# A change to a kernel

A Trainium2 kernel in Tile for eight cores. Each change is traced through the code before it is run; then its result is given, and at the end why.

## The inputs

From the reference program:

~~~python
kernel_name = 'mk_recurrent_d2_jaxref_r8_69b37c'
~~~

The reference program's inputs, by name, type and shape, before any split over the cores:

~~~text
L0_attn_x: bfloat16 [8, 512, 128]
L0_attn_Wq: bfloat16 [128, 128]
L0_attn_bq: bfloat16 [128]
L0_attn_Wk: bfloat16 [128, 128]
L0_attn_bk: bfloat16 [128]
L0_attn_Wv: bfloat16 [128, 128]
L0_attn_bv: bfloat16 [128]
L0_ffn_gate: bfloat16 [128, 8]
L0_ffn_W1: bfloat16 [8, 128, 256]
L0_ffn_b1: bfloat16 [8, 256]
L0_ffn_W2: bfloat16 [8, 256, 128]
L0_ffn_b2: bfloat16 [8, 128]
L1_attn_norm_w: bfloat16 [128]
L1_attn_in_proj_w: bfloat16 [512, 128]
L1_attn_conv_w: bfloat16 [256, 4]
L1_attn_conv_b: bfloat16 [256]
L1_attn_x_proj_w: bfloat16 [40, 256]
L1_attn_dt_proj_w: bfloat16 [256, 8]
L1_attn_dt_proj_b: bfloat16 [256]
L1_attn_A_log: bfloat16 [256, 16]
L1_attn_D: bfloat16 [256]
L1_attn_out_proj_w: bfloat16 [128, 256]
L1_ffn_centroids: bfloat16 [8, 128]
L1_ffn_gamma: bfloat16 [8, 128]
L1_ffn_beta: bfloat16 [8, 128]
L1_ffn_W1: bfloat16 [8, 512, 128]
L1_ffn_b1: bfloat16 [8, 512]
L1_ffn_W2: bfloat16 [8, 128, 512]
L1_ffn_b2: bfloat16 [8, 128]
~~~

## The kernel

This version passes the check below. Lines that stand in the diff are not repeated here, as marked.

~~~python
import concourse.bass as bass
from concourse import mybir
from concourse.masks import make_identity
from contextlib import ExitStack
F32 = mybir.dt.float32
BF = mybir.dt.bfloat16
HF = mybir.dt.float16
AF = mybir.ActivationFunctionType
OP = mybir.AluOpType
AX = mybir.AxisListType
EPS = 1e-5
NEG = -1.0e30
T, D, TB = 512, 128, 4
E0, H0 = 8, 256
E1, F1 = 8, 512
DI, NS = 256, 16
def input_shard_spec():
    return {"L0_attn_x": (("core_a", "core_b", "hbm"), None, None)}
def kernel(tc, ins, outs):
    nc = tc.nc
    V, S, G, PE, SP = nc.vector, nc.scalar, nc.gpsimd, nc.tensor, nc.sync
    out = outs[0]
    with ExitStack() as ctx:
        cst = ctx.enter_context(tc.tile_pool(name="cst", bufs=1))
# ... lines 25 to 36 stand in the diff
        def con(shape, dt, name):
# ... lines 38 to 55 stand in the diff
            t = con([128, n], BF, name)
            eng.memset(t[:], 0.0)
            return t
# ... lines 59 to 114 stand in the diff
                V.bn_stats(st[:, k, :], src[:, t, :])
            for k, t in enumerate(tbs):
# ... lines 117 to 160 stand in the diff
            lg = sb([128, TB, 8], F32, "lg")
            V.tensor_tensor(lg[:], plg[:, 32:40].unsqueeze(1).to_broadcast([128, TB, 8]), b3(mv0[:, :, 0]), op=OP.mult)
            V.tensor_tensor(lg[:], plg[:, 0:32].rearrange("p (t e) -> p t e", e=8), lg[:], op=OP.subtract)
            m1 = sb([128, TB], F32, "m1")
            V.tensor_reduce(m1[:], lg[:], axis=AX.X, op=OP.max)
            dl = sb([128, TB, 8], F32, "dl")
            V.tensor_tensor(dl[:], lg[:], b3(m1[:]), op=OP.subtract)
            V.tensor_tensor(dl[:], dl[:], b3(r0[:]), op=OP.mult)
            ex0 = sb([128, TB, 8], F32, "ex0")
            S.activation(ex0[:], dl[:], AF.Exp)
            eq = sb([128, TB, 8], F32, "eq")
            V.tensor_scalar(eq[:], dl[:], 0.0, NEG, op0=OP.is_ge, op1=OP.mult)
            V.tensor_tensor(eq[:], eq[:], dl[:], op=OP.add)
            m2 = sb([128, TB], F32, "m2")
            V.tensor_reduce(m2[:], eq[:], axis=AX.X, op=OP.max)
            mk = sb([128, TB, 8], F32, "mk")
            V.tensor_tensor(mk[:], dl[:], b3(m2[:]), op=OP.is_ge)
            yield
            V.tensor_tensor(mk[:], mk[:], ex0[:], op=OP.mult)
            ssum = sb([128, TB], F32, "ssum")
            V.tensor_reduce(ssum[:], mk[:], axis=AX.X, op=OP.add)
            zsum = sb([128, TB], F32, "zsum")
            V.tensor_reduce(zsum[:], ex0[:], axis=AX.X, op=OP.add)
            V.scalar_tensor_tensor(ssum[:], zsum[:], 1e-12, ssum[:], op0=OP.mult, op1=OP.max)
            V.reciprocal(ssum[:], ssum[:])
            V.tensor_tensor(wgt[:], mk[:], b3(ssum[:]), op=OP.mult)
            V.tensor_copy(wgp[:, :, 0:8], wgt[:])
            yield
# ... lines 189 to 318 stand in the diff
        for i in range(2):
            for k in range(4):
                G.tensor_scalar(cdg[:, i, k, :], idb[:], cw32[:, i, k:k + 1], 1.0, op0=OP.mult, op1=OP.mult)
        ddg = con([128, 2, 128], HF, "ddg")
        for i in range(2):
            G.tensor_scalar(ddg[:, i, :], idb[:], vcol[:, 19 + i:20 + i], 0.5, op0=OP.mult, op1=OP.mult)
        cvw = con([128, 2, 4, 128], HF, "cvw")
        zw, wot = con([128, 2, 128], HF, "zw"), con([128, 2, 128], HF, "wot")
        xpt = con([128, 2, 128], HF, "xpt")
        dtpt = con([128, DI], BF, "dtpt")
        cgt = con([128, 24], F32, "cgt")
        centh = con([128, 8], BF, "centh")
        wdt = con([128, 2, DI], HF, "wdt")
        dtpp = con([128, 2, 128], BF, "dtpp")
        G.memset(dtpp[:], 0.0)
        G.tensor_copy(dtpp[:, :, 0:8], dtp[:])
        xpz = con([128, DI], BF, "xpz")
        G.memset(xpz[:], 0.0)
        G.tensor_copy(xpz[0:8, :], xpn[0:8, :])
        G.memset(xpt[:], 0.0)
        def prep1():
            for i in range(2):
                p = ps("pcw")
                mm(p[:], winp[:, i, :], cdg[:, i, :, :].rearrange("p k d -> p (k d)"))
                S.mul(cvw[:, i, :, :].rearrange("p k d -> p (k d)"), p[:], vcol[:, 16:17])
        def prep2():
            p = ps("pzw")
            for i in range(2):
                mm(p[:, i * 128:(i + 1) * 128], winp[:, 2 + i, :], idb[:])
                mm(p[:, 256 + i * 128:384 + i * 128], wout[:, i * 128:(i + 1) * 128], idb[:])
            S.mul(zw[:].rearrange("p i d -> p (i d)"), p[:, 0:256], vcol[:, 16:17])
            S.mul(wot[:].rearrange("p i d -> p (i d)"), p[:, 256:512], 0.5)
            p = ps("pxp")
            for i in range(2):
                mm(p[:, i * 128:(i + 1) * 128], xpn[:, i * 128:(i + 1) * 128], idb[:])
                mm(p[:, 256 + i * 128:384 + i * 128], dtpp[:, i, :], idb[:])
            S.copy(dtpt[:], p[:, 256:512])
            S.mul(xpt[:, :, 0:40], p[:, 0:256].rearrange("p (i d) -> p i d", d=128)[:, :, 0:40], 0.5)
        def prep3():
            p = ps("pwd")
# ... lines 359 to 387 stand in the diff
        G.memset(bet8[:], 0.0)
# ... lines 389 to 396 stand in the diff
                mm(p[:], cvw[:, i, k, :], hnt[:, 1 + k:1 + k + T], k == 0, False)
            mm(p[:], cbr[:, i * 128:(i + 1) * 128], ones[:], False, True)
# ... lines 399 to 415 stand in the diff
        pdt, cls = [], []
        for i in range(2):
            p = ps("pdt")
            for j in range(2):
                mm(p[:], wdt[:, j, i * 128:(i + 1) * 128], xi[:, j, :], j == 0, j == 1)
            pdt.append(p)
        pc = ps("pc")
        for i in range(2):
            mm(pc[:], xpt[:, i, :], xi[:, i, :], i == 0, i == 1)
        pbt = ps("pbt")
        for t in range(TB):
            for i in range(2):
                mm(pbt[:, t * 16:(t + 1) * 16], xi[:, i, t * 128:(t + 1) * 128], xpt[:, i, 8:24], i == 0, i == 1)
        for i in range(2):
            cl = rot.tile([128, T], F32, name="cl", tag="th")
            V.tensor_scalar(cl[:], pdt[i][:], vcol[:, 17 + i:18 + i], 40.0, op0=OP.add, op1=OP.min)
            S.activation(cl[:], cl[:], AF.Exp)
            S.activation(cl[:], cl[:], AF.Ln, bias=1.0)
            cls.append(cl)
            if i == 0:
                csb = sb([128, T], HF, "csb")
                S.copy(csb[0:40, :], pc[0:40, :])
                cdr = nc.dram_tensor("cdr", [NS, T], HF)
                SP.dma_start(out=cdr[:, :], in_=csb[24:40, :])
                crep = sb([128, NS, T], HF, "crep")
                for q in range(8):
# ... lines 442 to 447 stand in the diff
        bd = sb([128, 8, TB, 128, 2], HF, "bd", "big")
        def mk_bd(sp):
            V.tensor_tensor(bd[:, sp, :, :, :], id2[:].unsqueeze(1).to_broadcast([128, TB, 128, 2]),
                            bt[:, :, 2 * sp:2 * sp + 2].unsqueeze(2).to_broadcast([128, TB, 128, 2]), op=OP.mult)
        def delta(i):
            V.scalar_tensor_tensor(dlt[:, i, :], pdt[i][:], vcol[:, 17 + i:18 + i], cls[i][:], op0=OP.add, op1=OP.max)
            V.scalar_tensor_tensor(du[:, i, :], dlt[:, i, :], 0.5, xi[:, i, :], op0=OP.mult, op1=OP.mult)
            p2 = ps("pdu")
            for t in range(TB):
                mm(p2[:, t * 128:(t + 1) * 128], du[:, i, t * 128:(t + 1) * 128], idh[:])
            S.copy(dut[:, :, i * 128:(i + 1) * 128], p2[:].rearrange("p (t d) -> p t d", d=128))
        mk_bd(0)
        delta(0)
        mk_bd(1)
        delta(1)
# ... lines 463 to 494 stand in the diff
            V.tensor_reduce(mx[:], sc, axis=AX.X, op=OP.max)
            V.tensor_tensor(ohp[:, :, 0:8], sc, b3(mx[:]), op=OP.is_ge)
            yield
            p = ps("poh")
            for t in range(TB):
                mm(p[:, t * 128:(t + 1) * 128], ohp[:, t, :], idh[:])
            oht = sb([128, T], HF, "oht")
            S.copy(oht[:].rearrange("p (c b) -> p b c", b=TB), p[:].rearrange("p (b c) -> p b c", b=TB))
            mdr = nc.dram_tensor("mdr", [E1, T], HF)
            SP.dma_start(out=mdr[:, :], in_=oht[0:8, :])
# ... lines 505 to 513 stand in the diff
            V.tensor_scalar(al[:], al[:], 1.0, None, op0=OP.add)
            V.reciprocal(al[:], al[:])
            am = sb([128, TB, 8], F32, "am")
            V.tensor_tensor(am[:], ohp[:, :, 0:8], b3(al[:]), op=OP.mult)
            V.tensor_copy(amp[:, :, 0:8], am[:])
            yield
            p = ps("pam")
            for t in range(TB):
                mm(p[:, t * 128:(t + 1) * 128], amp[:, t, :], idh[:])
            amT = sb([128, T], HF, "amT")
            S.copy(amT[:], p[:])
            yield
            p = ps("pb1")
            for e in range(E1):
                mm(p[:], bet8[:, e, :], w11t[:, 0, e * F1:(e + 1) * F1], e == 0, False)
            mm(p[:], idb[:], b11[:], False, True)
            S.copy(b1f[:], p[:])
            yield
            xm = sb([128, E1, T], HF, "xm")
            for e in range(E1):
                V.tensor_tensor(xm[:, e, :], hnt[:, 4:T + 4], mrep[:, e, :], op=OP.mult)
                yield
            a1 = sb([128, 4, T], HF, "a1")
            for f in range(4):
                p = ps("pu1")
                for e in range(E1):
                    mm(p[:], w11g[:, e, f * 128:(f + 1) * 128], xm[:, e, :], e == 0, False)
                    if e == 3:
                        yield
                mm(p[:], b1f[:, f * 128:(f + 1) * 128], oht[:], False, True)
                S.activation(a1[:, f, :], p[:], AF.Relu)
                yield
            acc = ps("pffn", "acc")
            a1r = a1[:].rearrange("p f (c b) -> p f b c", b=TB)
            pend = []
            def flush():
                while pend:
                    t, hf, yw = pend.pop(0)
                    sl = slice(t * 128, (t + 1) * 128)
                    for e4 in range(4):
                        mm(acc[:, sl], idh[:], yw[:, e4, :], False, hf == 1 and e4 == 3)
            for t in range(TB):
                sl = slice(t * 128, (t + 1) * 128)
                mm(acc[:, sl], amT[:, sl], b21[:], t == 0, False)
                mm(acc[:, sl], idh[:], xn1[:, t, :], False, False)
                for hf in range(2):
                    p = ps("py1")
                    for f in range(4):
                        mm(p[:], a1r[:, f, t, :], w21t[:, f, hf * 512:(hf + 1) * 512], f == 0, f == 3)
                    flush()
                    yw = rot.tile([128, 4, 128], HF, name="yw")
                    for e4 in range(4):
                        S.mul(yw[:, e4, :], p[:, e4 * 128:(e4 + 1) * 128], am[:, t, hf * 4 + e4:hf * 4 + e4 + 1])
                    pend.append((t, hf, yw))
                    yield
            flush()
            yield
            c40 = con([128, 1], F32, "c40")
            G.memset(c40[:], 40.0)
            sg = sb([128, T], F32, "sg")
            S.activation(sg[:], acc[:], AF.Relu, bias=c40[:])
            S.activation(sg[:], sg[:], AF.Exp, scale=-1.0, bias=c40[:])
            yield
            S.activation(sg[:], sg[:], AF.Ln, bias=1.0)
            S.activation(sg[:], sg[:], AF.Exp, scale=-1.0)
            yield
            g1 = sb([128, T], F32, "g1")
            V.tensor_tensor(g1[:], acc[:], sg[:], op=OP.mult)
# ... lines 582 to 589 stand in the diff
        pbs, das, hs, hcs = {}, {}, {}, {}
        py = {}
        def stage_b(u):
            i, s = divmod(u, NS)
            da = rot.tile([128, T], F32, name="da", bufs=5)
            S.activation(da[:], dlt[:, i, :], AF.Exp, scale=nega[:, i, s:s + 1])
            pb = ps("pb", "pb")
            for t in range(TB):
                mm(pb[:, t * 128:(t + 1) * 128], dut[:, t, i * 128:(i + 1) * 128], bd[:, s // 2, t, :, s % 2])
            das[u], pbs[u] = da, pb
        def stage_s(u):
            i, s = divmod(u, NS)
            if s == 0:
                py[i] = ps("py", "acc")
                mm(py[i][:], ddg[:, i, :], xi[:, i, :], True, False)
            h = rot.tile([128, T], HF, name="h", bufs=8)
            V.tensor_tensor_scan(h[:], das.pop(u)[:], pbs.pop(u)[:], 0.0, op0=OP.mult, op1=OP.add)
            hc = rot.tile([128, T], HF, name="hc", bufs=5)
            (V if u in DVE_C else G).tensor_tensor(hc[:], h[:], crep[:, s, :], op=OP.mult)
            hcs[u] = hc
        yz_done = {}
        def stage_y(u):
            i, s = divmod(u, NS)
            mm(py[i][:], idh[:], hcs.pop(u)[:], False, s == NS - 1)
        LAG = 3
        stage_b(0)
        stage_b(1)
        po = None
        for u in range(N + LAG):
            if u < N:
                stage_s(u)
                if u % 2 == 0 and u // 2 + 2 < 8:
                    mk_bd(u // 2 + 2)
            if u + 2 < N:
                stage_b(u + 2)
            if u - LAG >= 0:
                stage_y(u - LAG)
                if u - LAG == NS - 1:
                    V.tensor_tensor(yz[:, 0, :], py[0][:], zs[:, 0, :], op=OP.mult)
            if u >= 1:
                next(bg, None)
            if 8 <= u:
                next(bg, None)
        for _ in bg:
            pass
        V.tensor_tensor(yz[:, 1, :], py[1][:], zs[:, 1, :], op=OP.mult)
        po = ps("po", "acc")
# ... lines 637 to 643 stand in the diff
        mine = sb([128, T], BF, "mine")
        for k in range(2):
            cs = slice(k * 256, (k + 1) * 256)
            V.tensor_tensor(x2[:, cs], po[:, cs], M["g1"][:, cs], op=OP.mult)
            V.tensor_tensor(mine[:, cs], x2[:, cs], x1f[:, cs], op=OP.add)
        every = sb([128, 8, T], BF, "every")
        with tc.collective(replica_groups=[list(range(8))], shared_outs=[every[:]], sems=1) as cc:
            (recv,) = cc.sems
            cc.remote_dma_broadcast_einops(every[:], mine[:], remote_sem=recv, repeat="R p f -> S p R f")
            cc.wait_inc(recv, 16, acquire=[every[:]])
        SP.dma_start(out=out[:, :, :].rearrange("r (p t) d -> p r (t d)", t=TB), in_=every[:])
~~~

## The check

Each version is built for the chip and then run in the instruction-level simulator with its race detector on. The run must end, and the outputs must be finite and agree with the reference within bounds. A version can fail by a data race, a semaphore race, a deadlock, NaN or inf, wrong values, a read of memory that it has not written, or a refusal by the build. The simulator fills memory that was never written with NaN and refuses most reads of bytes that still belong to an earlier tile. Tile gives a tile its slot at its first write; tiles of one tag take their slots in the order in which the code first writes them, while other ready work may be reordered; a deadlock over slots is found when the kernel is built.

## Change 1, to the kernel above

~~~diff
--- before.py
+++ after.py
@@ -25,12 +25,12 @@
         wk = ctx.enter_context(tc.tile_pool(name="wk", bufs=1))
         rot = ctx.enter_context(tc.tile_pool(name="rot", bufs=4))
         pp = ctx.enter_context(tc.tile_pool(name="pp", bufs=1, space=bass.MemoryType.PSUM))
-        flip = [0]
+        flip, solo = [0], [False]
         def ps(name, tag=None, shape=(128, 512), dt=F32):
             if tag is None:
                 flip[0] += 1
-                tag = ("pa", "pa", "pa", "pb", "pb")[flip[0] % 5]
-            bufs = {"pa": 3, "pb": 2, "acc": 3}[tag]
+                tag = "pa" if solo[0] or flip[0] % 2 else "pb"
+            bufs = {"pa": 3, "pb": 3, "acc": 2}[tag]
             return pp.tile(list(shape), dt, name=name, tag=tag, bufs=bufs)
         def sb(shape, dt, name, tag=None):
             return wk.tile(shape, dt, name=name, tag=tag or name)
@@ -38,18 +38,8 @@
             return cst.tile(shape, dt, name=name)
         def mm(o, a, b, start=True, stop=True):
             PE.matmul(o, lhsT=a, rhs=b, start=start, stop=stop, skip_group_check=True)
+        ctx.enter_context(tc.manual_schedule())
         S.preload_act_table_set("exp_and_others")
-        xb = sb([128, TB, D], BF, "xb")
-        SP.dma_start(out=xb[:], in_=ins["L0_attn_x"][0, :, :].rearrange("(p tb) d -> p tb d", tb=TB))
-        gateb, wq, wkk, wv = con([128, E0], BF, "gateb"), con([128, 128], BF, "wq"), con([128, 128], BF, "wkk"), con([128, 128], BF, "wv")
-        bqc = con([128, 1], BF, "bqc")
-        S.dma_start(out=gateb[:], in_=ins["L0_ffn_gate"][:, :])
-        S.dma_start(out=wq[:], in_=ins["L0_attn_Wq"][:, :])
-        S.dma_start(out=wkk[:], in_=ins["L0_attn_Wk"][:, :])
-        S.dma_start(out=wv[:], in_=ins["L0_attn_Wv"][:, :])
-        w10 = con([128, E0, H0], BF, "w10")
-        for q in range(2):
-            SP.dma_start(out=w10[:, q * 4:q * 4 + 4, :], in_=ins["L0_ffn_W1"][q * 4:q * 4 + 4, :, :].rearrange("e d h -> d e h"))
         wrm = con([128, T], BF, "wrm")
         V.memset(wrm[:], 0.0)
         def zpad(n, name, eng=V):
@@ -59,56 +49,66 @@
         vecs = zpad(128, "vecs")
         b20 = zpad(128, "b20")
         bvr = zpad(128, "bvr")
-        S.dma_start(out=bqc[:], in_=ins["L0_attn_bq"][:].rearrange("(h o) -> h o", o=1))
-        S.dma_start(out=vecs[0:16, :], in_=ins["L0_ffn_b1"][:, :].rearrange("e (j h) -> (e j) h", h=128))
-        ones = con([128, T], BF, "ones")
-        V.memset(ones[:], 1.0)
         idb = con([128, 128], BF, "idb")
         make_identity(nc, idb[:])
+        cgb = zpad(128, "cgb")
+        xpn = zpad(DI, "xpn")
+        cbr = zpad(DI, "cbr")
+        b11 = zpad(F1, "b11")
+        b21 = zpad(128, "b21")
+        nhalf = con([128, 4], F32, "nhalf")
+        V.memset(nhalf[:], -0.5)
+        xb = sb([128, TB, D], BF, "xb")
+        gateb, wq, wkk, wv = con([128, E0], BF, "gateb"), con([128, 128], BF, "wq"), con([128, 128], BF, "wkk"), con([128, 128], BF, "wv")
+        bqc = con([128, 1], BF, "bqc")
+        w10 = con([128, E0, H0], BF, "w10")
+        w20 = con([128, E0, 2, 128], BF, "w20")
+        winp = con([128, 4, 128], BF, "winp")
+        cwb = con([128, 2, 4], BF, "cwb")
+        wout = con([128, DI], BF, "wout")
+        dtp = con([128, 2, 8], BF, "dtp")
+        alog = con([128, 2, NS], BF, "alog")
+        w11t = con([128, 1, E1 * F1], BF, "w11t")
+        w21t = con([128, 4, E1 * 128], BF, "w21t")
+        SP.dma_start(out=xb[:], in_=ins["L0_attn_x"][0, :, :].rearrange("(p tb) d -> p tb d", tb=TB))
+        S.dma_start(out=gateb[:], in_=ins["L0_ffn_gate"][:, :])
+        SP.dma_start(out=wkk[:], in_=ins["L0_attn_Wk"][:, :])
+        S.dma_start(out=wq[:], in_=ins["L0_attn_Wq"][:, :])
+        S.dma_start(out=bqc[:], in_=ins["L0_attn_bq"][:].rearrange("(h o) -> h o", o=1))
+        S.dma_start(out=wv[:], in_=ins["L0_attn_Wv"][:, :])
+        G.dma_start(out=vecs[0:16, :], in_=ins["L0_ffn_b1"][:, :].rearrange("e (j h) -> (e j) h", h=128))
         G.dma_start(out=vecs[16:17, :], in_=ins["L1_attn_norm_w"][:].rearrange("(o h) -> o h", o=1))
         G.dma_start(out=vecs[17:19, :], in_=ins["L1_attn_dt_proj_b"][:].rearrange("(o h) -> o h", o=2))
         G.dma_start(out=vecs[19:21, :], in_=ins["L1_attn_D"][:].rearrange("(o h) -> o h", o=2))
-        G.dma_start(out=bvr[0:1, :], in_=ins["L0_attn_bv"][:].rearrange("(o h) -> o h", o=1))
-        G.dma_start(out=b20[0:8, :], in_=ins["L0_ffn_b2"][:, :])
-        w20 = con([128, E0, 2, 128], BF, "w20")
-        SP.dma_start(out=w20[:], in_=ins["L0_ffn_W2"][:, :, :].rearrange("e (j h) d -> h e j d", h=128))
-        winp = con([128, 4, 128], BF, "winp")
-        SP.dma_start(out=winp[:], in_=ins["L1_attn_in_proj_w"][:, :].rearrange("(i e) d -> e i d", e=128))
-        cwb = con([128, 2, 4], BF, "cwb")
+        for q in range(2):
+            SP.dma_start(out=w10[:, q * 4:q * 4 + 4, :], in_=ins["L0_ffn_W1"][q * 4:q * 4 + 4, :, :].rearrange("e d h -> d e h"))
+        ones = con([128, T], BF, "ones")
+        V.memset(ones[:], 1.0)
+        SP.dma_start(out=bvr[0:1, :], in_=ins["L0_attn_bv"][:].rearrange("(o h) -> o h", o=1))
         SP.dma_start(out=cwb[:], in_=ins["L1_attn_conv_w"][:, :].rearrange("(i e) k -> e i k", e=128))
-        wout = con([128, DI], BF, "wout")
-        SP.dma_start(out=wout[:], in_=ins["L1_attn_out_proj_w"][:, :])
-        dtp = con([128, 2, 8], BF, "dtp")
-        SP.dma_start(out=dtp[:], in_=ins["L1_attn_dt_proj_w"][:, :].rearrange("(i e) k -> e i k", e=128))
-        alog = con([128, 2, NS], BF, "alog")
-        SP.dma_start(out=alog[:], in_=ins["L1_attn_A_log"][:, :].rearrange("(i e) k -> e i k", e=128))
-        xpn = zpad(DI, "xpn", G)
-        cbr = zpad(DI, "cbr", G)
-        cgb = zpad(128, "cgb", G)
-        b11 = zpad(F1, "b11", G)
-        b21 = zpad(128, "b21", G)
-        SP.dma_start(out=xpn[0:40, :], in_=ins["L1_attn_x_proj_w"][:, :])
-        SP.dma_start(out=cbr[0:1, :], in_=ins["L1_attn_conv_b"][:].rearrange("(o h) -> o h", o=1))
         SP.dma_start(out=cgb[0:8, :], in_=ins["L1_ffn_centroids"][:, :])
         SP.dma_start(out=cgb[8:16, :], in_=ins["L1_ffn_gamma"][:, :])
         SP.dma_start(out=cgb[16:24, :], in_=ins["L1_ffn_beta"][:, :])
+        SP.dma_start(out=xpn[0:40, :], in_=ins["L1_attn_x_proj_w"][:, :])
+        SP.dma_start(out=winp[:], in_=ins["L1_attn_in_proj_w"][:, :].rearrange("(i e) d -> e i d", e=128))
+        SP.dma_start(out=dtp[:], in_=ins["L1_attn_dt_proj_w"][:, :].rearrange("(i e) k -> e i k", e=128))
+        SP.dma_start(out=b20[0:8, :], in_=ins["L0_ffn_b2"][:, :])
+        for q in range(2):
+            SP.dma_start(out=w20[:, q * 4:q * 4 + 4, :, :], in_=ins["L0_ffn_W2"][q * 4:q * 4 + 4, :, :].rearrange("e (j h) d -> h e j d", h=128))
+        SP.dma_start(out=wout[:], in_=ins["L1_attn_out_proj_w"][:, :])
+        SP.dma_start(out=alog[:], in_=ins["L1_attn_A_log"][:, :].rearrange("(i e) k -> e i k", e=128))
+        SP.dma_start(out=cbr[0:1, :], in_=ins["L1_attn_conv_b"][:].rearrange("(o h) -> o h", o=1))
         SP.dma_start(out=b11[0:8, :], in_=ins["L1_ffn_b1"][:, :])
         SP.dma_start(out=b21[0:8, :], in_=ins["L1_ffn_b2"][:, :])
-        w11t = con([128, 1, E1 * F1], BF, "w11t")
         SP.dma_start_transpose(out=w11t[:], in_=ins["L1_ffn_W1"][:, :, :].rearrange("e f d -> (e f) d"))
-        w21t = con([128, 4, E1 * 128], BF, "w21t")
         SP.dma_start_transpose(out=w21t[:], in_=ins["L1_ffn_W2"][:, :, :].rearrange("e d f -> (e d) f"))
         idh = con([128, 128], HF, "idh")
         G.tensor_copy(idh[:], idb[:])
-        negi = con([128, 128], BF, "negi")
-        G.tensor_scalar(negi[:], idb[:], NEG, 1.0, op0=OP.mult, op1=OP.mult)
-        id2 = con([128, 128, 2], HF, "id2")
-        G.tensor_copy(id2[:], idb[:].unsqueeze(2).to_broadcast([128, 128, 2]))
         def warm(n, N=512):
             p = ps("pwarm", "acc")
             for _ in range(n):
                 mm(p[:, 0:N], wrm[:, 0:128], wrm[:, 0:N])
-        warm(6)
+        warm(5)
         def stats(dst, src, nm, tbs):
             st = sb([128, len(tbs), 6], F32, nm + "st%d" % tbs[0])
             for k, t in enumerate(tbs):
@@ -117,44 +117,47 @@
                 V.bn_aggr(dst[:, t, :], st[:, k, :])
         mv0 = sb([128, TB, 2], F32, "mv0")
         stats(mv0, xb, "l0", range(TB))
-        nhalf = con([128, 4], F32, "nhalf")
-        V.memset(nhalf[:], -0.5)
         r0 = sb([128, TB], F32, "r0")
         ve0 = sb([128, TB], F32, "ve0")
         V.tensor_scalar(ve0[:], mv0[:, :, 1], EPS, None, op0=OP.add)
         G.tensor_tensor(r0[:], ve0[:], nhalf[:], op=OP.pow)
+        negi = con([128, 128], BF, "negi")
+        G.tensor_scalar(negi[:], idb[:], NEG, 1.0, op0=OP.mult, op1=OP.mult)
+        id2 = con([128, 128, 2], HF, "id2")
+        G.tensor_copy(id2[:], idb[:].unsqueeze(2).to_broadcast([128, 128, 2]))
         pxr = ps("pxr")
         for t in range(TB):
             mm(pxr[:, t * 128:(t + 1) * 128], xb[:, t, :], idb[:])
         xtr = sb([128, T], BF, "xtr")
         S.copy(xtr[:], pxr[:])
+        xn = sb([128, TB, D], HF, "xn")
+        for t in range(TB):
+            V.tensor_scalar(xn[:, t, :], xb[:, t, :], mv0[:, t, 0:1], r0[:, t:t + 1], op0=OP.subtract, op1=OP.mult)
+        plg = ps("plg")
+        for t in range(TB):
+            mm(plg[:, t * 8:t * 8 + 8], xtr[:, t * 128:(t + 1) * 128], gateb[:])
+        mm(plg[:, 32:40], ones[:, 0:128], gateb[:])
         pm = ps("pm")
         mm(pm[:, 0:128], wq[:], wkk[:])
         mm(pm[:, 128:129], wkk[:], bqc[:])
-        mm(pm[:, 256:384], wv[:], idb[:])
-        mm(pm[:, 384:512], vecs[:], idb[:])
         mqk = con([128, 128], HF, "mqk")
         S.mul(mqk[:], pm[:, 0:128], 1.0 / 128)
         ccol = con([128, 1], F32, "ccol")
         S.mul(ccol[:], pm[:, 128:129], 1.0 / 128)
-        plg = ps("plg")
-        for t in range(TB):
-            mm(plg[:, t * 8:t * 8 + 8], xtr[:, t * 128:(t + 1) * 128], gateb[:])
-        mm(plg[:, 32:40], ones[:, 0:128], gateb[:])
-        warm(4)
-        xn = sb([128, TB, D], HF, "xn")
-        for t in range(TB):
-            V.tensor_scalar(xn[:, t, :], xb[:, t, :], mv0[:, t, 0:1], r0[:, t:t + 1], op0=OP.subtract, op1=OP.mult)
+        warm(2)
         pxt = ps("pxt")
         for t in range(TB):
             mm(pxt[:, t * 128:(t + 1) * 128], xn[:, t, :], idh[:])
         xnt = sb([128, T], HF, "xnt")
         S.copy(xnt[:, 0:256], pxt[:, 0:256])
         V.tensor_copy(xnt[:, 256:512], pxt[:, 256:512])
+        pm2 = ps("pm2")
+        mm(pm2[:, 256:384], wv[:], idb[:])
+        mm(pm2[:, 384:512], vecs[:], idb[:])
         vcol = con([128, 24], F32, "vcol")
-        V.tensor_copy(vcol[:], pm[:, 384:408])
+        V.tensor_copy(vcol[:], pm2[:, 384:408])
         wvt = con([128, 128], HF, "wvt")
-        V.tensor_copy(wvt[:], pm[:, 256:384])
+        S.copy(wvt[:], pm2[:, 256:384])
         def b3(a):
             return a.unsqueeze(2).to_broadcast([128, TB, 8])
         def gating():
@@ -189,130 +192,10 @@
         wgt = sb([128, TB, 8], F32, "wgt")
         wgp = sb([128, TB, 128], HF, "wgp")
         G.memset(wgp[:], 0.0)
-        a0 = sb([128, E0, 2, T], HF, "a0", "big")
-        l1n = [0]
-        def l1(n, dve=()):
-            for _ in range(n):
-                k = l1n[0]
-                l1n[0] += 1
-                e, j = k // 2, k % 2
-                p = ps("pu0")
-                mm(p[:], w10[:, e, j * 128:(j + 1) * 128], xnt[:])
-                bcol = vcol[:, k:k + 1]
-                if k in dve:
-                    V.tensor_scalar(a0[:, e, j, :], p[:], bcol, 0.0, op0=OP.add, op1=OP.max)
-                else:
-                    S.activation(a0[:, e, j, :], p[:], AF.Relu, bias=bcol)
-        pg = ps("pg")
-        mm(pg[:], mqk[:], xnt[:])
-        gT = sb([128, T], HF, "gT")
-        S.activation(gT[:], pg[:], AF.Identity, bias=ccol[:])
-        gt = gating()
-        next(gt)
-        l1(2)
-        nmx = sb([128, TB], BF, "nmx")
-        for lb in range(TB):
-            sl = slice(lb * 128, (lb + 1) * 128)
-            p = ps("psc")
-            mm(p[:], gT[:, sl], xnt[:], True, False)
-            mm(p[:, sl], idb[:], negi[:], False, True)
-            V.tensor_reduce(nmx[:, lb:lb + 1], p[:], axis=AX.X, op=OP.max, negate=True)
-        pvv = ps("pvv")
-        for t in range(TB):
-            sl = slice(t * 128, (t + 1) * 128)
-            mm(pvv[:, sl], xnt[:, sl], wvt[:], True, False)
-            mm(pvv[:, sl], ones[:, 0:128], bvr[:], False, True)
-        v1 = sb([128, TB, 129], HF, "v1")
-        G.memset(v1[:, :, 128:129], 1.0)
-        S.copy(v1[:, :, 0:128], pvv[:].rearrange("p (t d) -> p t d", d=128))
-        l1(3)
-        next(gt)
-        pt = sb([128, TB, T], HF, "pt")
-        for mb in range(TB):
-            sl = slice(mb * 128, (mb + 1) * 128)
-            p = ps("pst")
-            mm(p[:], xnt[:, sl], gT[:], True, False)
-            mm(p[:, sl], idb[:], negi[:], False, False)
-            for lb in range(TB):
-                mm(p[:, lb * 128:(lb + 1) * 128], nmx[:, lb:lb + 1].to_broadcast([128, 128]), idb[:], False, lb == TB - 1)
-            S.activation(pt[:, mb, :], p[:], AF.Exp)
-            l1(2, (6, 8, 10, 12))
-        l1(3, (13, 15))
-        pwt = ps("pwt")
-        for t in range(TB):
-            mm(pwt[:, t * 128:(t + 1) * 128], wgp[:, t, :], idh[:])
-        wgT = sb([128, T], HF, "wgT")
-        S.copy(wgT[:], pwt[:])
-        rs = sb([128, TB], F32, "rs")
-        att = sb([128, TB, D], F32, "att")
-        for k in range(2):
-            pk = ps("patt")
-            for q in range(2):
-                lb = 2 * k + q
-                for mb in range(TB):
-                    mm(pk[:, q * 129:(q + 1) * 129], pt[:, mb, lb * 128:(lb + 1) * 128], v1[:, mb, :], mb == 0, mb == TB - 1)
-            pv3 = pk[:, 0:258].rearrange("p (t d) -> p t d", d=129)
-            V.reciprocal(rs[:, 2 * k:2 * k + 2], pv3[:, :, 128])
-            for q in range(2):
-                lb = 2 * k + q
-                V.tensor_scalar(att[:, lb, :], pv3[:, q, 0:128], rs[:, lb:lb + 1], 0.5, op0=OP.mult, op1=OP.mult)
-        pmoe = ps("pmoe", "acc")
-        x1 = sb([128, TB, D], F32, "x1")
-        xf = sb([128, TB, D], F32, "xf")
-        G.tensor_copy(xf[:], xb[:])
-        mv1 = sb([128, TB, 2], F32, "mv1")
-        va = sb([128, TB], F32, "va")
-        rr = sb([128, TB], F32, "rr")
-        hn = sb([128, TB, D], HF, "hn")
-        hnt = sb([128, T + 4], HF, "hnt")
-        G.memset(hnt[:, 0:4], 0.0)
-        hl = sb([128, TB, D], HF, "hl")
-        hlt = sb([128, T], HF, "hlt")
-        hnr = hnt[:, 4:T + 4].rearrange("p (c b) -> p b c", b=TB)
-        hlr = hlt[:].rearrange("p (c b) -> p b c", b=TB)
-        th0 = sb([128, T], F32, "th0")
-        pend = []
-        def acc_flush():
-            while pend:
-                t, hf, yw = pend.pop(0)
-                sl = slice(t * 128, (t + 1) * 128)
-                for e4 in range(4):
-                    mm(pmoe[:, sl], idh[:], yw[:, e4, :], False, hf == 1 and e4 == 3)
-        def moe0_tb(t):
-            sl = slice(t * 128, (t + 1) * 128)
-            mm(pmoe[:, sl], wgT[:, sl], b20[:], t == 0, False)
-            for hf in range(2):
-                p = ps("py0")
-                for e4 in range(4):
-                    e = hf * 4 + e4
-                    for j in range(2):
-                        mm(p[:, e4 * 128:(e4 + 1) * 128], a0[:, e, j, sl], w20[:, e, j, :], j == 0, j == 1)
-                acc_flush()
-                yw = rot.tile([128, 4, 128], HF, name="yw")
-                V.tensor_tensor(yw[:], p[:].rearrange("p (e d) -> p e d", d=128),
-                                wgt[:, t, hf * 4:hf * 4 + 4].unsqueeze(2).to_broadcast([128, 4, 128]), op=OP.mult)
-                pend.append((t, hf, yw))
-        def x1_half(k):
-            cs = slice(k * 256, (k + 1) * 256)
-            ts = slice(2 * k, 2 * k + 2)
-            S.activation(th0[:, cs], pmoe[:, cs], AF.Tanh, scale=0.5)
-            xv = x1[:, ts, :].rearrange("p t d -> p (t d)")
-            V.scalar_tensor_tensor(xv, th0[:, cs], 1.0, pmoe[:, cs], op0=OP.add, op1=OP.mult)
-            V.tensor_tensor(xv, xv, att[:, ts, :].rearrange("p t d -> p (t d)"), op=OP.mult)
-            V.tensor_tensor(xv, xv, xf[:, ts, :].rearrange("p t d -> p (t d)"), op=OP.add)
-            stats(mv1, x1, "l1", [2 * k, 2 * k + 1])
-            V.tensor_scalar(va[:, ts], mv1[:, ts, 1], 1.0 + EPS, EPS * EPS, op0=OP.mult, op1=OP.add)
-            G.tensor_tensor(rr[:, ts], va[:, ts], nhalf[:, ts], op=OP.pow)
-        def hn_half(k):
-            for t in (2 * k, 2 * k + 1):
-                V.tensor_scalar(hn[:, t, :], x1[:, t, :], mv1[:, t, 0:1], rr[:, t:t + 1], op0=OP.subtract, op1=OP.mult)
-        pht = [None]
-        def ht_half(k):
-            if k == 0:
-                pht[0] = ps("pht")
-            for t in (2 * k, 2 * k + 1):
-                mm(pht[0][:, t * 128:(t + 1) * 128], hn[:, t, :], idh[:])
-            S.copy(hnr[:, 2 * k:2 * k + 2, :], pht[0][:, k * 256:(k + 1) * 256].rearrange("p (b c) -> p b c", b=2))
+        ohp = sb([128, TB, 128], HF, "ohp")
+        amp = sb([128, TB, 128], HF, "amp")
+        G.memset(ohp[:], 0.0)
+        G.memset(amp[:], 0.0)
         cdg = con([128, 2, 4, 128], BF, "cdg")
         cw32 = con([128, 2, 4], F32, "cw32")
         G.tensor_copy(cw32[:], cwb[:])
@@ -359,29 +242,48 @@
             for i in range(2):
                 mm(p[:, i * 256:(i + 1) * 256], xpz[:, i * 128:(i + 1) * 128], dtpt[:])
             S.mul(wdt[:].rearrange("p i d -> p (i d)"), p[:], 0.5)
+        def prep0():
             p = ps("pcg")
             mm(p[:, 0:128], cgb[:], idb[:])
-            S.copy(cgt[:], p[:, 0:24])
+            V.tensor_copy(cgt[:], p[:, 0:24])
         nega = con([128, 2, NS], F32, "nega")
-        moe0_tb(0)
-        prep1()
-        moe0_tb(1)
-        acc_flush()
-        prep2()
-        moe0_tb(2)
-        x1_half(0)
-        prep3()
-        moe0_tb(3)
-        acc_flush()
-        S.activation(nega[:], alog[:], AF.Exp)
-        G.tensor_scalar(nega[:], nega[:], -1.0, 1.0, op0=OP.mult, op1=OP.mult)
-        hn_half(0)
-        ht_half(0)
-        warm(2)
-        x1_half(1)
-        hn_half(1)
-        warm(6)
-        ht_half(1)
+        a0 = sb([128, E0, 2, T], HF, "a0", "big")
+        l1n = [0]
+        def l1(n, dve=()):
+            for _ in range(n):
+                k = l1n[0]
+                l1n[0] += 1
+                e, j = k // 2, k % 2
+                p = ps("pu0")
+                mm(p[:], w10[:, e, j * 128:(j + 1) * 128], xnt[:])
+                bcol = vcol[:, k:k + 1]
+                if k in dve:
+                    V.tensor_scalar(a0[:, e, j, :], p[:], bcol, 0.0, op0=OP.add, op1=OP.max)
+                else:
+                    S.activation(a0[:, e, j, :], p[:], AF.Relu, bias=bcol)
+        pg = ps("pg")
+        mm(pg[:], mqk[:], xnt[:])
+        gT = sb([128, T], HF, "gT")
+        S.activation(gT[:], pg[:], AF.Identity, bias=ccol[:])
+        gt = gating()
+        next(gt)
+        l1(2)
+        nmx = sb([128, TB], BF, "nmx")
+        for lb in range(TB):
+            sl = slice(lb * 128, (lb + 1) * 128)
+            p = ps("psc")
+            mm(p[:], gT[:, sl], xnt[:], True, False)
+            mm(p[:, sl], idb[:], negi[:], False, True)
+            V.tensor_reduce(nmx[:, lb:lb + 1], p[:], axis=AX.X, op=OP.max, negate=True)
+        pvv = ps("pvv")
+        for t in range(TB):
+            sl = slice(t * 128, (t + 1) * 128)
+            mm(pvv[:, sl], xnt[:, sl], wvt[:], True, False)
+            mm(pvv[:, sl], ones[:, 0:128], bvr[:], False, True)
+        v1 = sb([128, TB, 129], HF, "v1")
+        G.memset(v1[:, :, 128:129], 1.0)
+        S.copy(v1[:, :, 0:128], pvv[:].rearrange("p (t d) -> p t d", d=128))
+        prep0()
         G.tensor_copy(centh[:], cgt[:, 0:8])
         w11g = con([128, E1, F1], HF, "w11g")
         bet8 = con([128, E1, 128], BF, "bet8")
@@ -389,8 +291,122 @@
         for e in range(E1):
             G.tensor_copy(bet8[:, e, e:e + 1], cgt[:, 16 + e:17 + e])
         b1f = con([128, F1], HF, "b1f")
+        for e in range(E1):
+            G.tensor_scalar(w11g[:, e, :], w11t[:, 0, e * F1:(e + 1) * F1], cgt[:, 8 + e:9 + e], 1.0, op0=OP.mult, op1=OP.mult)
+        l1(3)
+        next(gt)
+        pt = sb([128, TB, T], HF, "pt")
+        for mb in range(TB):
+            sl = slice(mb * 128, (mb + 1) * 128)
+            p = ps("pst")
+            mm(p[:], xnt[:, sl], gT[:], True, False)
+            mm(p[:, sl], idb[:], negi[:], False, False)
+            for lb in range(TB):
+                mm(p[:, lb * 128:(lb + 1) * 128], nmx[:, lb:lb + 1].to_broadcast([128, 128]), idb[:], False, lb == TB - 1)
+            S.activation(pt[:, mb, :], p[:], AF.Exp)
+            l1(2, (6, 8, 10, 12))
+        l1(3, (13, 15))
+        pwt = ps("pwt")
+        for t in range(TB):
+            mm(pwt[:, t * 128:(t + 1) * 128], wgp[:, t, :], idh[:])
+        wgT = sb([128, T], HF, "wgT")
+        S.copy(wgT[:], pwt[:])
+        rs = sb([128, TB], F32, "rs")
+        att = sb([128, TB, D], F32, "att")
+        for k in range(2):
+            pk = ps("patt")
+            for q in range(2):
+                lb = 2 * k + q
+                for mb in range(TB):
+                    mm(pk[:, q * 129:(q + 1) * 129], pt[:, mb, lb * 128:(lb + 1) * 128], v1[:, mb, :], mb == 0, mb == TB - 1)
+            pv3 = pk[:, 0:258].rearrange("p (t d) -> p t d", d=129)
+            V.reciprocal(rs[:, 2 * k:2 * k + 2], pv3[:, :, 128])
+            for q in range(2):
+                lb = 2 * k + q
+                V.tensor_scalar(att[:, lb, :], pv3[:, q, 0:128], rs[:, lb:lb + 1], 0.5, op0=OP.mult, op1=OP.mult)
+        pmoe = ps("pmoe", "acc")
+        x1 = sb([128, TB, D], F32, "x1")
+        mv1 = sb([128, TB, 2], F32, "mv1")
+        va = sb([128, TB], F32, "va")
+        rr = sb([128, TB], F32, "rr")
+        hn = sb([128, TB, D], HF, "hn")
+        hnt = sb([128, T + 4], HF, "hnt")
+        G.memset(hnt[:, 0:4], 0.0)
+        hnr = hnt[:, 4:T + 4].rearrange("p (c b) -> p b c", b=TB)
+        th0 = sb([128, T], F32, "th0")
+        pend = []
+        def acc_flush(keep=0):
+            while len(pend) > keep:
+                t, hf, yw = pend.pop(0)
+                sl = slice(t * 128, (t + 1) * 128)
+                for e4 in range(4):
+                    mm(pmoe[:, sl], idh[:], yw[:, e4, :], False, hf == 1 and e4 == 3)
+        def moe0_tb(t):
+            sl = slice(t * 128, (t + 1) * 128)
+            mm(pmoe[:, sl], wgT[:, sl], b20[:], t == 0, False)
+            for hf in range(2):
+                p = ps("py0")
+                for e4 in range(4):
+                    e = hf * 4 + e4
+                    for j in range(2):
+                        mm(p[:, e4 * 128:(e4 + 1) * 128], a0[:, e, j, sl], w20[:, e, j, :], j == 0, j == 1)
+                acc_flush(1)
+                yw = rot.tile([128, 4, 128], HF, name="yw")
+                V.tensor_tensor(yw[:], p[:].rearrange("p (e d) -> p e d", d=128),
+                                wgt[:, t, hf * 4:hf * 4 + 4].unsqueeze(2).to_broadcast([128, 4, 128]), op=OP.mult)
+                pend.append((t, hf, yw))
+        def x1_half(k):
+            if k == 0:
+                acc_flush(2)
+            else:
+                acc_flush()
+            cs = slice(k * 256, (k + 1) * 256)
+            ts = slice(2 * k, 2 * k + 2)
+            S.activation(th0[:, cs], pmoe[:, cs], AF.Tanh, scale=0.5)
+            xv = x1[:, ts, :].rearrange("p t d -> p (t d)")
+            V.scalar_tensor_tensor(xv, th0[:, cs], 1.0, pmoe[:, cs], op0=OP.add, op1=OP.mult)
+            V.tensor_tensor(xv, xv, att[:, ts, :].rearrange("p t d -> p (t d)"), op=OP.mult)
+            V.tensor_tensor(xv, xv, xb[:, ts, :].rearrange("p t d -> p (t d)"), op=OP.add)
+            stats(mv1, x1, "l1", [2 * k, 2 * k + 1])
+            V.tensor_scalar(va[:, ts], mv1[:, ts, 1], 1.0 + EPS, EPS * EPS, op0=OP.mult, op1=OP.add)
+            G.tensor_tensor(rr[:, ts], va[:, ts], nhalf[:, ts], op=OP.pow)
+        def hn_half(k):
+            for t in (2 * k, 2 * k + 1):
+                V.tensor_scalar(hn[:, t, :], x1[:, t, :], mv1[:, t, 0:1], rr[:, t:t + 1], op0=OP.subtract, op1=OP.mult)
+        pht = [None]
+        def ht_half(k):
+            if k == 0:
+                pht[0] = ps("pht")
+            for t in (2 * k, 2 * k + 1):
+                mm(pht[0][:, t * 128:(t + 1) * 128], hn[:, t, :], idh[:])
+            S.copy(hnr[:, 2 * k:2 * k + 2, :], pht[0][:, k * 256:(k + 1) * 256].rearrange("p (b c) -> p b c", b=2))
+        moe0_tb(0)
+        moe0_tb(1)
+        prep1()
+        moe0_tb(2)
+        x1_half(0)
+        moe0_tb(3)
+        hn_half(0)
+        acc_flush()
+        ht_half(0)
+        x1_half(1)
+        prep2()
+        prep3()
+        S.activation(nega[:], alog[:], AF.Exp)
+        V.tensor_scalar(nega[:], nega[:], -1.0, None, op0=OP.mult)
+        hn_half(1)
+        warm(4)
+        ht_half(1)
         xi = sb([128, 2, T], HF, "xi")
         zs = sb([128, 2, T], HF, "zs")
+        zth, zsb, pz = [], [], []
+        for i in range(2):
+            p = ps("pz")
+            mm(p[:], zw[:, i, :], hnt[:, 4:T + 4])
+            a = sb([128, T], HF, "zth%d" % i)
+            S.activation(a[:], p[:], AF.Tanh, scale=0.5)
+            zth.append(a)
+            pz.append(p)
         for i in range(2):
             p = ps("pxi")
             for k in range(4):
@@ -399,17 +415,11 @@
             th = rot.tile([128, T], F32, name="th")
             S.activation(th[:], p[:], AF.Tanh, scale=0.5)
             V.scalar_tensor_tensor(xi[:, i, :], th[:], 1.0, p[:], op0=OP.add, op1=OP.mult)
-        zth, zsb = [], []
-        for i in range(2):
-            p = ps("pz")
-            mm(p[:], zw[:, i, :], hnt[:, 4:T + 4])
-            a = sb([128, T], HF, "zth%d" % i)
+        S.preload_act_table_set("natural_log_exp_and_others")
+        for i in range(2):
             b = sb([128, T], HF, "zsb%d" % i)
-            S.activation(a[:], p[:], AF.Tanh, scale=0.5)
-            S.copy(b[:], p[:])
-            zth.append(a)
+            S.copy(b[:], pz[i][:])
             zsb.append(b)
-        S.preload_act_table_set("natural_log_exp_and_others")
         dlt = sb([128, 2, T], F32, "dlt")
         du = sb([128, 2, T], HF, "du")
         dut = sb([128, TB, DI], HF, "dut")
@@ -442,6 +452,15 @@
                     SP.dma_start(out=crep[:, q * 2:(q + 1) * 2, :], in_=cdr[q * 2:(q + 1) * 2, :].partition_broadcast(128))
         bt = sb([128, TB, NS], HF, "bt")
         V.tensor_copy(bt[:].rearrange("p t s -> p (t s)"), pbt[:, 0:64])
+        ve1 = sb([128, TB], F32, "ve1")
+        rho = sb([128, TB], F32, "rho")
+        G.tensor_scalar(ve1[:], mv1[:, :, 1], EPS, 1.0, op0=OP.add, op1=OP.mult)
+        G.tensor_tensor(rho[:], ve1[:], nhalf[:], op=OP.pow)
+        G.tensor_tensor(rho[:], rho[:], va[:], op=OP.mult)
+        G.tensor_tensor(rho[:], rho[:], rr[:], op=OP.mult)
+        xn1 = sb([128, TB, D], HF, "xn1")
+        for t in range(TB):
+            G.tensor_scalar(xn1[:, t, :], hn[:, t, :], rho[:, t:t + 1], 1.0, op0=OP.mult, op1=OP.mult)
         for i in range(2):
             G.tensor_tensor(zs[:, i, :], zth[i][:], zsb[i][:], op=OP.mult)
             G.tensor_tensor(zs[:, i, :], zs[:, i, :], zsb[i][:], op=OP.add)
@@ -463,32 +482,9 @@
         x1f = x1[:].rearrange("p t d -> p (t d)")
         M = {}
         def moe1():
-            hl32 = sb([128, TB, D], F32, "hl32")
-            for t in range(TB):
-                G.tensor_scalar(hl32[:, t, :], x1[:, t, :], mv1[:, t, 0:1], rr[:, t:t + 1], op0=OP.subtract, op1=OP.mult)
-            G.tensor_tensor(hl[:], hl32[:], hn[:], op=OP.subtract)
-            ve1 = sb([128, TB], F32, "ve1")
-            r1 = sb([128, TB], F32, "r1")
-            G.tensor_scalar(ve1[:], mv1[:, :, 1], EPS, 1.0, op0=OP.add, op1=OP.mult)
-            G.tensor_tensor(r1[:], ve1[:], nhalf[:], op=OP.pow)
-            xn1 = sb([128, TB, D], HF, "xn1")
-            for t in range(TB):
-                G.tensor_scalar(xn1[:, t, :], x1[:, t, :], mv1[:, t, 0:1], r1[:, t:t + 1], op0=OP.subtract, op1=OP.mult)
-            M["xn1"] = xn1
-            ohp = sb([128, TB, 128], HF, "ohp")
-            amp = sb([128, TB, 128], HF, "amp")
-            G.memset(ohp[:], 0.0)
-            G.memset(amp[:], 0.0)
-            yield
-            p = ps("phl")
-            for t in range(TB):
-                mm(p[:, t * 128:(t + 1) * 128], hl[:, t, :], idh[:])
-            S.copy(hlr[:, :, :], p[:].rearrange("p (b c) -> p b c", b=TB))
-            yield
             psc = ps("psc1")
             for t in range(TB):
-                mm(psc[:, t * 8:t * 8 + 8], hnr[:, t, :], centh[:], True, False)
-                mm(psc[:, t * 8:t * 8 + 8], hlr[:, t, :], centh[:], False, True)
+                mm(psc[:, t * 8:t * 8 + 8], hnr[:, t, :], centh[:])
             sc = psc[:, 0:32].rearrange("p (t e) -> p t e", e=8)
             yield
             mx = sb([128, TB], F32, "mx")
@@ -505,9 +501,7 @@
             mrep = sb([128, E1, T], HF, "mrep")
             SP.dma_start(out=mrep[:], in_=mdr[:, :].partition_broadcast(128))
             al = sb([128, TB], F32, "al")
-            V.tensor_tensor(al[:], va[:], rr[:], op=OP.mult)
-            V.tensor_tensor(al[:], al[:], r1[:], op=OP.mult)
-            V.tensor_tensor(al[:], al[:], mx[:], op=OP.mult)
+            V.tensor_tensor(al[:], rho[:], mx[:], op=OP.mult)
             V.tensor_scalar(al[:], al[:], -1.0, 80.0, op0=OP.mult, op1=OP.min)
             S.activation(al[:], al[:], AF.Exp)
             yield
@@ -582,8 +576,7 @@
             M["g1"] = g1
             yield
         bg = moe1()
-        for e in range(E1):
-            G.tensor_scalar(w11g[:, e, :], w11t[:, 0, e * F1:(e + 1) * F1], cgt[:, 8 + e:9 + e], 1.0, op0=OP.mult, op1=OP.mult)
+        solo[0] = True
         yz = sb([128, 2, T], HF, "yz")
         DVE_C = (7, 15, 23, 29, 31)
         N = 2 * NS
@@ -637,7 +630,7 @@
         yzr = yz[:].rearrange("p i (c b) -> p i b c", b=TB)
         for t in range(TB):
             sl = slice(t * 128, (t + 1) * 128)
-            mm(po[:, sl], idh[:], M["xn1"][:, t, :], True, False)
+            mm(po[:, sl], idh[:], xn1[:, t, :], True, False)
             for i in range(2):
                 mm(po[:, sl], yzr[:, i, t, :], wot[:, i, :], False, i == 1)
         x2 = sb([128, T], F32, "x2")
~~~

### Trace

1. The hunks in order.
- H1: PSUM tags change from pa 3, pb 2, acc 3 to pa 3, pb 3, acc 2. Untagged tiles alternate pa/pb by the parity of `flip[0]`, or all take pa once `solo[0]` is set.
- H2: `tc.manual_schedule()` is entered. The loads and zero pads are reordered, and `w20` comes in two DMAs.
- H3: `warm(5)`; `negi` and `id2` are built later.
- H4: `xn`, `plg` and `pm` are reordered; `pm2` is split from `pm`; `wvt` is copied by the Scalar engine.
- H5: the expert block moves below the weight preparation; `ohp` and `amp` are zeroed early.
- H6: `prep0` is split from `prep3`, `acc_flush(keep)` is new, `w11g` is built early, `xf` becomes `xb`, and `hl`/`hlt` go.
- H7: `pz` is computed before `pxi`, and its copies come after it.
- H8: `rho` and `xn1 = hn * rho` replace `r1` and the old `xn1`.
- H9: `moe1` loses `hl32`, `phl` and two yields; `al` uses `rho`.
- H10: `solo[0] = True`; the late `w11g` loop goes; `po` reads `xn1`.

2. Bank total: 3 + 3 + 2 = 8 tiles of one 2 KiB bank. The Trainium skill's PSUM page gives 8 banks per partition, so the space fits.

3. Do the early pa/pb tiles cycle safely? Flips: `pxr` 1 (pa), `plg` 2 (pb), `pm` 3 (pa), `pxt` 4 (pb), `pm2` 5 (pa), `pg` 6 (pb), then `l1(2)` takes 7 (pa) and 8 (pb). The fourth pb tile, flip 8, needs one of `plg`, `pxt` and `pg` free. The two reads of `plg` stand before the first yield of `gating`, and `next(gt)` precedes `l1(2)`. That closes it.

4. The middle trips: `psc` 9 to 12, `pvv` 13, `pcg` 14, `l1` and `pst` to 32, `pwt` 33, `patt` 34 and 35, `py0` 36 to 39, `pcw` 40 and 41, `py0` 42 to 45. Each is read in the code just after its matmuls. `pht` is 46 (pb) and lives until `ht_half(1)`, while 47 (pa), 48 (pb) and 49 (pa) are taken. Only two pb tiles are live.

5. `pz` 50 (pb) and 51 (pa) stay live across `pxi` 52 (pb) and 53 (pa): two per tag. `pdt` 54 (pb), 55 (pa), `pc` 56 (pb), `pbt` 57 (pa), `pdu` 58 (pb), 59 (pa): three live per tag at most. Later `stage_b` names pb explicitly, and `solo` keeps `moe1` on pa. At `stage_b(u + 2)` at most two pb tiles are live, since `stage_s(u)` has just consumed one. No cycle here.

6. `acc_flush(keep)`: after `moe0_tb(2)`, `pend` holds (2,0) and (2,1), because each half flushes down to one and then appends. `acc_flush(2)` in `x1_half(0)` therefore leaves those two, and columns 0 to 255 (t = 0, 1) are complete before the Tanh. `start` is True only at t == 0, so by the PSUM page's zero-region rule the later writes find clear bits and overwrite, then accumulate. Three live `yw` fit in 4 slots. Correct.

7. Values of `rho`: `rr = va^-0.5`, so `r1 * va * rr = r1 / rr`, and `hn * rho = (x1 - mean) * r1`, as the old `xn1`. `al` equals the old product. Dropping `hl` leaves scores from fp16 `hn` alone, so a near tie could pick another expert; the code cannot settle that. This is a possible F, not a certain one.

8. New names: `cgt` is written by `prep0` before `centh`, `w11g` and `bet8` read it. `ohp` and `amp` are memset before `moe1` writes columns 0 to 7. `pm2` columns 256 to 511 are written before `vcol` and `wvt` are read. `zw`, `wot`, `dtpt` and `wdt` come from `prep2` and `prep3` before first use. `w11g` on GpSimd waits for a transposing DMA that depends on no compute. `G.tensor_copy(centh[:], cgt[:, 0:8])` reads SBUF, so GpSimd touches no PSUM. Both transposes are on SP, one stream.

9. The acc tag now has 2 slots. Users in code order: `warm(5)`, `warm(2)`, `pmoe`, `warm(4)`, `py[0]`, then `pffn`, `py[1]`, `po`. `warm(4)` and `pmoe` make two tiles at most: fine. `py[0]` is first written at u = 0 and takes the slot of `pmoe`, whose last reads are in `x1_half(1)`.

10. When is `pffn` first written? Yields of `moe1` after the change: scores 1, `ohp` 2, `al` Exp 3, `amp` 4, `amT` 5, `b1f` 6, eight `xm` 7 to 14, four `pu1` trips of two yields 15 to 22. The 23rd `next` runs `acc = ps("pffn", "acc")`, `mm(acc[:, sl], amT[:, sl], b21[:], t == 0, False)`, and stops at yield 23. Calls of `next(bg, None)`: u = 1 to 7 give 7, u = 8 to 15 give 16. The 23rd is the second call at u = 15. `pffn` is taken at u = 15, in the slot `warm(4)` left.

11. Next user: u = 16 gives i = 1, s = 0, so `py[i] = ps("py", "acc")` and `mm(py[i][:], ddg[:, i, :], xi[:, i, :], True, False)`. Both slots are held. `py[0]` is still to receive `stage_y(13)`, `(14)`, `(15)` at u = 16, 17, 18, and is last read by `V.tensor_tensor(yz[:, 0, :], py[0][:], ...)` at u = 18. `pffn` is last read by `g1`, at the 34th `next` (yields 23 to 30, then 31, 32, 33), the first call of u = 21.

12. Can `py[1]` wait without blocking its releaser? Its first matmul is on the Tensor engine ahead, in code order, of the three `stage_y` matmuls that complete `py[0]`. Those precede the Vector multiply that frees the slot. If the Tensor queue follows the code, the matmul at u = 16 waits for the multiply at u = 18, which waits for matmuls queued behind it: a cycle. The `pffn` slot is no way out, since its matmuls are also queued behind. The skill says MATMULs start and complete in program order, so the chip will not step around it.

13. Could the scheduler move `stage_y(13)` to `(15)` ahead? Free scheduling could, as they do not depend on `py[1]`. But H2 enters `tc.manual_schedule()`, whose name states that the code's order is kept. Its body is not printed, which is the remaining doubt. With the former 3 acc slots, `py[0]`, `pffn` and `py[1]` had one each, so the count agrees with that constant.

14. Weighing: space, operands, the reordered loads, the `rho` algebra and the pa/pb rotation all hold. The score precision is a possible fault only. The acc cycle at u = 16 follows from the counts and, with the code's order kept, occurs on every run and is met when the kernel is built. The forecast is a deadlock over the acc slots, found by the build.

Verdict before the run: it deadlocks (chance of passing: 15 in 100).

### Result

The version deadlocked.

~~~text
concourse.bass_interp.DeadlockException: Deadlock detected!
Tile py_1116 (needed by I-1117, InstMatmult from kernel.py::40) is waiting for a slot of tag 'acc' of pool 'pp' (bufs=2); all of that tag's slots are held by pffn_1103, py_807.
If the tiles on a line above must be live at the same time, raise bufs= for their tag or give some of them another tag.
Core 0, ins I-1125, InstMatmult from kernel.py::40 deadlocked waiting for instruction I-1117, InstMatmult from kernel.py::40 to start in instruction I-1125
Core 0, ins I-1126, InstMatmult from kernel.py::40 deadlocked waiting for instruction I-1125, InstMatmult from kernel.py::40 to start in instruction I-1126
Core 0, ins I-1132, InstMatmult from kernel.py::40 deadlocked waiting for instruction I-1131, InstMatmult from concourse/kernels/
~~~

## Trying a fix

Steps 9 to 12 found it. `py_1116` is `py[1]`, first written by I-1117 at u = 16; `pffn_1103` and `py_807` (`py[0]`) hold both `acc` slots of `pp` (bufs=2). The message is cut after I-1132. A repair must keep `pffn` unwritten until `py[0]` is last read at u = 18.

~~~diff
--- before.py
+++ after.py
@@ -622,5 +622,5 @@
             if u >= 1:
                 next(bg, None)
-            if 8 <= u:
+            if 13 <= u:
                 next(bg, None)
         for _ in bg:
~~~

The 23rd `next` moves to u = 18: one call each for u = 1 to 12, two each for 13 to 17, making 22. It follows the multiply that reads `py[0]`, so `py[1]` has the free slot at u = 16 and `pffn` takes the other later. The 34th call falls at u = 23, before `po`. Bank counts stay 3, 3 and 2. The main risk left is the expert choice without `hl`, which the deadlock may have hidden. Chance of passing: 80 in 100.

The patched version passed the check.

The run confirms that two `acc` slots suffice when `pffn` is first written at u = 18; it was not run on a chip. The patch cures the fault for the check. It moves five `next` calls of `moe1` out of iterations 8 to 12 into later ones. "A repair must keep `pffn` unwritten" is false: writing `py[1]` only after `py[0]`'s last read, in `stage_y`, is another place. A third `acc` slot would undo part of the change.

## Why change 1 failed

A tile gets its slot at its first write, and a full tag makes that write wait. With the code's order kept, the read that frees the slot must not depend on matmuls queued behind the waiting one. The slot rule is the stated Tile behaviour; the message shows the waits within the queue.

Before the change `moe1` had two more yields, so `pffn` came at the 25th call, the second at u = 16, just after `py[1]`. The third `acc` slot let `py[0]`, `py[1]` and `pffn` be live together.

On a chip. The build stops while the instructions are being ordered, so no program exists and nothing reaches a chip.

The trace in hindsight. Steps 10 to 12 decided it, and they hold: the 23rd call at u = 15, the request at u = 16 and the releases at u = 18 and u = 21 all recount correctly.

Two statements are guesses on slot choice: step 9, "takes the slot of `pmoe`", and step 10, "in the slot `warm(4)` left". Only the count of two matters. Step 13 rested on the name `manual_schedule`; the message's waits on earlier matmuls support it.

Step 7's doubt about scores without `hl` is settled for this check: the patched version drops `hl` too and passes.

To carry over. When a change cuts the slots of a tag, fixes the order of the code or moves a first write or a last read, list the tag's first writes and last reads in code order, generator calls included. Check that the read that frees a slot depends on nothing queued behind the first write that waits for that slot.
